# A change to a kernel

A Trainium2 kernel in raw Bass for eight cores. Each change is traced through the code before it is run; then its result is given, and at the end why.

## The inputs

From the reference program:

~~~python
kernel_name = 'mk_dlrm_tower_d1_rec_r8_9a5cf5'
~~~

The reference program's inputs, by name, type and shape, before any split over the cores:

~~~text
dense_ctx: float32 [512, 16]
ids: int32 [512, 48]
tbl_0: float32 [125000, 32]
tbl_1: float32 [1250, 32]
tbl_2: float32 [1000, 32]
tbl_3: float32 [1000, 32]
tbl_4: float32 [125000, 32]
tbl_5: float32 [1250, 32]
tbl_6: float32 [1250, 32]
tbl_7: float32 [1250, 32]
tbl_8: float32 [1250, 32]
tbl_9: float32 [12500, 32]
tbl_10: float32 [1000, 32]
tbl_11: float32 [1250, 32]
tbl_12: float32 [1250, 32]
tbl_13: float32 [1250, 32]
tbl_14: float32 [1000, 32]
tbl_15: float32 [12500, 32]
tbl_16: float32 [12500, 32]
tbl_17: float32 [125000, 32]
tbl_18: float32 [1000, 32]
tbl_19: float32 [12500, 32]
tbl_20: float32 [125000, 32]
tbl_21: float32 [125000, 32]
tbl_22: float32 [12500, 32]
tbl_23: float32 [1250, 32]
tbl_24: float32 [1000, 32]
tbl_25: float32 [1000, 32]
tbl_26: float32 [1000, 32]
tbl_27: float32 [12500, 32]
tbl_28: float32 [1000, 32]
tbl_29: float32 [12500, 32]
tbl_30: float32 [1250, 32]
tbl_31: float32 [125000, 32]
tbl_32: float32 [1250, 32]
tbl_33: float32 [12500, 32]
tbl_34: float32 [1250, 32]
tbl_35: float32 [1000, 32]
tbl_36: float32 [1250, 32]
tbl_37: float32 [12500, 32]
tbl_38: float32 [1250, 32]
tbl_39: float32 [1250, 32]
tbl_40: float32 [1000, 32]
tbl_41: float32 [1000, 32]
tbl_42: float32 [12500, 32]
tbl_43: float32 [1000, 32]
tbl_44: float32 [12500, 32]
tbl_45: float32 [1000, 32]
tbl_46: float32 [1250, 32]
tbl_47: float32 [1000, 32]
W_top1: float32 [208, 512]
b_top1: float32 [512]
W_top2: float32 [512, 256]
b_top2: float32 [256]
W_top3: float32 [256, 1]
L0_rec_W0: float32 [2304, 128]
L0_rec_b0: float32 [128]
L0_rec_W1: float32 [3072, 128]
L0_rec_b1: float32 [128]
~~~

## The kernel

This version passes the check below.

~~~python
from collections import namedtuple
from contextlib import ExitStack
import numpy as np
import concourse.bass as bass
from concourse import mybir
F32 = mybir.dt.float32
F32R = mybir.dt.float32r
F16 = mybir.dt.float16
I32 = mybir.dt.int32
ALU = mybir.AluOpType
ACT = mybir.ActivationFunctionType
AX_X = mybir.AxisListType.X
CORES = 8
NF, K = 48, 32
BATCH = 512 // CORES
C0, HID = 128, 64
N = 512
TB = N // K
TILES = BATCH // TB
NB = 6
NG = 16
NJ1 = HID // NG
NFB = NF // NB
HALF = N // 2
N1, N2, ND = 512, 256, 16
M1, M2 = N1 // 128, N2 // 128
O_ROW = 64
LANES0 = O_ROW + NF
X0_ROWS = [slice(0, O_ROW), slice(O_ROW, LANES0)]
GATHERS0 = TB // 2
QUARTER = HALF // 2
FPG = 128 // TB
GATHERS = NF // FPG
IDS = GATHERS0 + (TILES - 1) * GATHERS
XLO = 64
XROWS = XLO + NF
COVER = [
    [[4, 5, 6, 7, 8, 9, 10, 11, 16, 17, 34, 35, 40, 41, 46, 47],
     [0, 1, 2, 3, 22, 23, 24, 25, 26, 27, 28, 29, 36, 37, 38, 39]],
    [[10, 11, 12, 13, 14, 15, 16, 17, 18, 19, 20, 21, 22, 23, 32, 38],
     [6, 7, 8, 9, 28, 29, 30, 31, 33, 34, 35, 36, 37, 39, 40, 41]],
    [[16, 17, 28, 29, 30, 31, 32, 33, 34, 35, 42, 43, 44, 45, 46, 47],
     [0, 1, 2, 3, 4, 5, 12, 13, 14, 15, 18, 19, 20, 21, 22, 23]],
    [[4, 5, 16, 17, 18, 19, 22, 23, 28, 29, 36, 37, 38, 39, 40, 41],
     [0, 1, 2, 3, 20, 21, 24, 25, 26, 27, 42, 43, 44, 45, 46, 47]],
    [[2, 4, 5, 10, 11, 12, 23, 25, 28, 29, 30, 31, 32, 33, 34, 35],
     [0, 6, 7, 8, 9, 13, 14, 15, 16, 17, 22, 24, 26, 27, 40, 41]],
    [[10, 11, 18, 19, 20, 21, 22, 23, 34, 35, 42, 43, 44, 45, 46, 47],
     [0, 1, 2, 3, 4, 5, 12, 14, 17, 30, 31, 32, 33, 38, 40, 41]],
    [[10, 11, 12, 13, 14, 15, 16, 17, 28, 29, 34, 35, 40, 41, 46, 47],
     [4, 5, 24, 25, 26, 27, 30, 31, 32, 33, 36, 37, 38, 39, 42, 43]],
    [[6, 7, 8, 9, 10, 11, 22, 23, 24, 25, 26, 27, 28, 29, 46, 47],
     [0, 1, 2, 3, 4, 5, 36, 37, 38, 39, 40, 41, 42, 43, 44, 45]],
]
NI0 = (NB, 4)
CH0, CH1 = sum(NI0), NB * NJ1
SEL_A1, SEL_A0, SEL_B = 0, NJ1, NJ1 + 2
NSEL = SEL_B + NB
W_LOTS = [[slice(0, NB), slice(NB, CH0)], [slice(NB * j, NB * (j + 1)) for j in range(NJ1)]]
B_PARTS = [(0, 3), (3, NB)]
WARM_UP = 11
Step = namedtuple("Step", "q layer tile j half D P F")
def make_steps():
    plan = [
        (0, 0, 0, 0, 2, 0, 4), (0, 0, 1, 0, 2, 0, 2), (0, 0, 0, 1, 0, 3, 3), (0, 0, 1, 1, 0, 2, 2),
        (1, 0, 0, 0, 0, 3, 3), (1, 0, 1, 0, 0, 3, 3), (1, 0, 0, 1, 0, 3, 3), (1, 0, 1, 1, 0, 3, 3),
    ]
    layer_1 = [
        [None, None, (1, 3, 2), (1, 3, 2)],
        [(1, 3, 2), (1, 3, 2), (2, 3, 1), (1, 3, 2)],
        [(0, 4, 2), (1, 4, 1), (2, 3, 1), (0, 4, 2)],
        [(0, 4, 2), (1, 4, 1), (2, 3, 1), (2, 2, 2)],
    ]
    layer_0 = [(1, 3, 2), (1, 2, 1)]
    plan += [(0, 1, j, None, *layer_0[j]) for j in range(2)]
    plan += [(1, 0, j, None, *layer_1[0][j]) for j in range(2, NJ1)]
    for t in range(1, TILES):
        if t < TILES - 1:
            plan += [(0, t + 1, j, None, *layer_0[j]) for j in range(2)]
        plan += [(1, t, j, None, *layer_1[t][j]) for j in range(NJ1)]
    return [Step(q, *p) for q, p in enumerate(plan)]
STEPS = make_steps()
for _s in STEPS:
    assert _s.F >= 1 and _s.D + _s.P + _s.F == (NB if _s.layer else NI0[_s.j])
assert not STEPS[0].P
D_MOST, P_MOST, F_MOST = 2, 4, 2
DEPTH = 3
B_SLOTS = 3
GATHERS_FIRST = 3
GATHER_AFTER = (2, 3, 3, 6, 8, 9, 10, 11, 12)
assert GATHERS_FIRST + len(GATHER_AFTER) == (TILES - 2) * GATHERS
SPLIT_LOTS = [[slice(lot.start, lot.stop - min(s.F for s in STEPS if (s.layer, s.j) == (layer, j)))
               for j, lot in enumerate(lots)] for layer, lots in enumerate(W_LOTS)]
def find(layer, tile, j, half=None):
    return next(s for s in STEPS if (s.layer, s.tile, s.j) == (layer, tile, j) and s.half in (None, half))
def before(kind, q):
    return sum({"D": s.D, "P": s.P, "F": s.F}[kind] for s in STEPS[:max(q, 0)])
def steps_with(kind, q):
    return sum({"D": s.D, "P": s.P}[kind] > 0 for s in STEPS[:max(q + 1, 0)])
def lots_of(count):
    return [slice(i, min(i + 2, count)) for i in range(0, count, 2)]
def product_lots(s):
    return lots_of(s.P) if s.P == P_MOST else [slice(0, s.P)]
def cols(s):
    return (0, N) if s.half is None else (s.half * HALF, HALF)
def closes(s):
    return s.j == (NJ1 - 1 if s.layer else len(NI0) - 1)
A_DEPTH = 3
MAKE = {s.q: (s.q - A_DEPTH, 0) for s in STEPS}
MAKE[find(0, 0, 1, 1).q] = (0, 2)
MAKE[find(1, 0, 0, 0).q] = (find(0, 0, 0, 1).q, 5)
MAKE[find(1, 0, 0, 1).q] = (find(1, 0, 0, 0).q, 5)
MAKE[find(0, 1, 0).q] = (find(1, 0, 0, 1).q, 2)
for _t in range(1, TILES):
    for _s in (find(0, _t, 0), find(1, _t, 0)):
        MAKE[_s.q] = max(MAKE[_s.q], (_s.q - A_DEPTH, 4))
for _s in STEPS[A_DEPTH + 1:]:
    MAKE[_s.q] = max(MAKE[_s.q], MAKE[_s.q - 1])
RELU_0_AFTER = {t: find(0, t, 1).q + 2 for t in range(1, TILES)}
RELU_1_AFTER = [find(1, t, NJ1 - 1).q + 2 for t in range(TILES - 1)]
SPLIT_K_IN = {t: find(0, t, 1).q + 3 for t in range(1, TILES)}
SPLIT_X_AFTER = {t: (find(1, 0, 0, 0) if t == 1 else STEPS[find(0, t, 0).q - 3]) for t in range(1, TILES)}
def pair_lanes():
    rows = np.full((2, CH0, 128), -1)
    done = set()
    for j in range(2):
        for i in range(NI0[j]):
            for big_f in range(len(COVER)):
                for lane, g in enumerate(COVER[big_f][j]):
                    f = NB * big_f + i
                    if (min(f, g), max(f, g)) in done:
                        continue
                    done.add((min(f, g), max(f, g)))
                    rows[0, NB * j + i, NFB * lane + big_f] = f * NF + g
                    if f != g:
                        rows[1, NB * j + i, NFB * lane + big_f] = g * NF + f
    assert len(done) == NF * (NF + 1) // 2
    return rows
def selections():
    a0 = np.zeros((128, 2, 128), np.float32)
    a1 = np.zeros((128, NJ1, 128), np.float32)
    b = np.zeros((128, NB, 128), np.float32)
    for lane in range(128):
        big_g, big_f = divmod(lane, NFB)
        for j in range(2):
            g = COVER[big_f][j][big_g]
            a0[[g, XLO + g], j, lane] = 1
        for j in range(NJ1):
            a1[[NJ1 * big_g + j, HID + NJ1 * big_g + j], j, lane] = 1
        for i in range(NB):
            b[[NB * big_f + i, O_ROW + NB * big_f + i], i, lane] = 1
    return np.concatenate([a1, a0, b], axis=1).reshape(128, -1).astype(np.float16)
def tower_kernel(nc, tables, ids, select, w0_fg, w0_gf, w1, bias, dense_t, wt1, bt1, wt2, bt2, wt3, y):
    with ExitStack() as ctx:
        def sb(name, shape, dt):
            return ctx.enter_context(nc.sbuf_tensor(name, shape, dt))
        def bank(name):
            return ctx.enter_context(nc.psum_tensor(name, [128, N], F32))
        def sem(name):
            return ctx.enter_context(nc.semaphore(name))
        ids_and_bases = sb("ids_and_bases", [128, 2, IDS], I32)
        rows = sb("rows", [128, IDS], I32)
        x0 = sb("x0", [128, HALF], F32)
        gathered = sb("gathered", [128, TILES - 1, GATHERS * K], F32)
        x_raw = sb("x_raw", [NF, 2, N], F32)
        x_dram = [nc.dram_tensor(f"x_{t}", (GATHERS, FPG, TB, K), F32, kind="Internal").ap() for t in range(TILES)]
        x_stack = sb("x_stack", [128, 2, N], F32R)
        k_stack = sb("k_stack", [128, 2, N], F32R)
        sel = sb("sel", [128, SEL_B, 128], F32R)
        B = sb("B", [128, B_SLOTS, NB, N], F32)
        at = (nc.sbuf_base + 31) // 32 * 32
        c_p = sb("c_p", [128, DEPTH, P_MOST * N], F32)
        lo_p = nc.alloc_sbuf_tensor_at("lo_p", [128, DEPTH, P_MOST * N], F32R, offset=at)
        c_f = sb("c_f", [128, DEPTH, F_MOST * N], F32)
        hi_p = sb("hi_p", [128, DEPTH, P_MOST * N], F32R)
        hi_d = sb("hi_d", [128, DEPTH, D_MOST * N], F32R)
        lo_d = sb("lo_d", [128, DEPTH, D_MOST * N], F32R)
        w_full = [sb("w0_full", [128, CH0, C0], F32), sb("w1_full", [128, CH1, C0], F32)]
        w_hi = [sb("w0_hi", [128, CH0, C0], F32R), sb("w1_hi", [128, CH1, C0], F32R)]
        w_lo = [sb("w0_lo", [128, CH0, C0], F32R), sb("w1_lo", [128, CH1, C0], F32R)]
        biases = sb("biases", [128, 2 + M1 + M2], F32)
        r1 = sb("r1", [128, N], F32)
        s0 = sb("s0", [128, BATCH], F32)
        s1 = sb("s1", [128, BATCH], F32)
        wt1_sb = w_full[0][:].rearrange("p c n -> p (c n)")[:, 0:2 * N1].rearrange("p (c n) -> p c n", c=2)
        wt2_sb = sb("wt2_sb", [128, M1, N2], F32)
        wt3_sb = sb("wt3_sb", [128, M2], F32)
        h1 = sb("h1", [128, M1, BATCH], F32)
        h2 = sb("h2", [128, M2, BATCH], F32)
        y_sb = sb("y_sb", [1, BATCH], F32)
        flat_p = c_p[:].rearrange("p a n -> p (a n)")
        sel_raw = flat_p[:, 0:NSEL * 64].bitcast(F16).rearrange("p (s l) -> p s l", s=NSEL)
        gf_raw = flat_p[:, NSEL * 64:NSEL * 64 + CH0 * C0].rearrange("p (s l) -> p s l", s=CH0)
        x0_parts = hi_p[:, 0, 0:4 * HALF].rearrange("p (t h n) -> p t h n", t=2, h=2)
        sel_b0 = hi_p[:, 0, 4 * HALF:4 * HALF + NB * 128].rearrange("p (s l) -> p s l", s=NB)
        z0 = [bank("z0_even"), bank("z0_odd")]
        z1 = bank("z1")
        A = [bank(f"A_{i}") for i in range(A_DEPTH)]
        c_d = [bank("c_d_even"), bank("c_d_odd")]
        b_banks = [A[2], z0[1], z1]
        last = STEPS[-1].q
        h1_banks = [A[(last - 1) % A_DEPTH], A[(last - 2) % A_DEPTH], z1, z0[1]]
        h2_banks = [A[last % A_DEPTH], c_d[0]]
        y_bank = c_d[1]
        def sums_of(s):
            c, n = cols(s)
            if s.layer and s.tile == TILES - 1:
                return [(z[:, 0:HALF], slice(half * HALF, (half + 1) * HALF)) for half, z in enumerate((z0[1], z0[0]))]
            if s.layer:
                return [(z1[:, c:c + n], slice(0, n))]
            return [(z0[s.half if s.tile == 0 else (s.tile + 1) % 2][:, c:c + n], slice(0, n))]
        def part(buffer, s, count, depth=DEPTH):
            n = cols(s)[1]
            return buffer[:, s.q % depth, 0:count * n].rearrange("p (c n) -> p c n", n=n)
        ids_in = sem("ids_in")
        sel_in = sem("sel_in")
        w0_in = [sem(f"w0_in_{j}") for j in range(2)]
        w1_in = [sem(f"w1_in_{j}") for j in range(NJ1)]
        bias_in = sem("bias_in")
        mlp_in = sem("mlp_in")
        dense_in = sem("dense_in")
        rows_ready = sem("rows_ready")
        x0_in = [sem(f"x0_in_{half}") for half in range(2)]
        x0_hi = sem("x0_hi")
        x0_lo = sem("x0_lo")
        b0_psum = sem("b0_psum")
        b0_ready = sem("b0_ready")
        gather_done = [sem(f"gather_done_{t}") for t in range(TILES)]
        x_hi = sem("x_hi")
        x_lo = sem("x_lo")
        x_raw_out = [sem(f"x_raw_out_{t}") for t in range(TILES)]
        x_in = [sem(f"x_in_{t}") for t in range(TILES)]
        B_in = [[sem(f"B_in_{t}_{p}") for p in range(len(B_PARTS))] for t in range(TILES)]
        zeroed = sem("zeroed")
        x0_zeroed = sem("x0_zeroed")
        sel_b0_ready = sem("sel_b0_ready")
        sel_ready = sem("sel_ready")
        w0_summed = sem("w0_summed")
        w_hi_ready = [sem("w0_hi_ready"), sem("w1_hi_ready")]
        w_lo_ready = [sem("w0_lo_ready"), sem("w1_lo_ready")]
        A_ready = sem("A_ready")
        prod_d = sem("prod_d")
        prod_p = sem("prod_p")
        prod_f = sem("prod_f")
        hi_d_ready = sem("hi_d_ready")
        hi_p_ready = sem("hi_p_ready")
        lo_d_ready = sem("lo_d_ready")
        lo_p_ready = sem("lo_p_ready")
        used_f = sem("used_f")
        used_d = sem("used_d")
        used_p = sem("used_p")
        half_summed = sem("half_summed")
        relu0 = sem("relu0")
        relu1 = sem("relu1")
        k_hi = sem("k_hi")
        k_lo = sem("k_lo")
        sum0 = sem("sum0")
        sum1 = sem("sum1")
        h1_psum = sem("h1_psum")
        h1_ready = [sem("h1_ready_act"), sem("h1_ready_dve")]
        h2_psum = sem("h2_psum")
        h2_ready = [sem("h2_ready_act"), sem("h2_ready_dve")]
        y_psum = sem("y_psum")
        y_ready = sem("y_ready")
        y_out = sem("y_out")
        block = ctx.enter_context(nc.Block())
        def relus_before(tile, half=None):
            return (half or 0) if tile == 0 else tile + 1
        def wait_summed(eng, s):
            assert s.P or s.D
            if s.P:
                eng.wait_ge(used_p, steps_with("P", s.q))
            else:
                eng.wait_ge(used_d, steps_with("D", s.q))
        def wait_f_free(eng, s):
            if s.q >= DEPTH:
                eng.wait_ge(used_f, s.q - DEPTH + 1)
        def wait_d_free(eng, s):
            if steps_with("D", s.q - DEPTH):
                eng.wait_ge(used_d, steps_with("D", s.q - DEPTH))
        def wait_p_free(eng, s):
            if steps_with("P", s.q - DEPTH):
                eng.wait_ge(used_p, steps_with("P", s.q - DEPTH))
        @block.sync
        def _(sp):
            sp.dma_start(ids_and_bases[:], ids.rearrange("p (h i) -> p h i", h=2)).then_inc(ids_in, 16)
            sp.dma_start(sel_raw, select.rearrange("p (s l) -> p s l", s=NSEL)).then_inc(sel_in, 16)
            for j, lot in enumerate(W_LOTS[0]):
                sp.dma_start(w_full[0][:, lot, :], w0_fg[:, lot, :]).then_inc(w0_in[j], 16)
                sp.dma_start(gf_raw[:, lot, :], w0_gf[:, lot, :]).then_inc(w0_in[j], 16)
            sp.dma_start(biases[:, 0:2], bias).then_inc(bias_in, 16)
            for j, lot in enumerate(W_LOTS[1]):
                if j in (1, 2):
                    sp.wait_ge(x0_in[j - 1], 16 * (GATHERS0 // 2))
                sp.dma_start(w_full[1][:, lot, :], w1[:, lot, :]).then_inc(w1_in[j], 16)
            def send_x(t):
                sp.wait_ge(gather_done[t], 16 * GATHERS)
                sp.dma_start(x_dram[t].rearrange("j f b k -> (f b) j k"),
                             gathered[:, t - 1, :].rearrange("p (j k) -> p j k", k=K)).then_inc(x_raw_out[t], 16)
            def load_raw(t):
                sp.wait_ge(x_raw_out[t], 16)
                if t >= 3:
                    sp.wait_ge(x_lo, t - 2)
                sp.dma_start(x_raw[:, t % 2, :], x_dram[t].rearrange("j f b k -> (j f) (b k)")).then_inc(x_in[t], 16)
            def load_B(t, p):
                lo, hi = B_PARTS[p]
                if t >= B_SLOTS:
                    sp.wait_ge(prod_f, find(1, t - B_SLOTS, NJ1 - 1).q + 1)
                sp.dma_start(B[:, t % B_SLOTS, lo:hi, :], x_dram[t].rearrange("j f b k -> (j f) (b k)")
                             .rearrange("(o F i) n -> o F i n", i=NB, o=1)[:, :, lo:hi, :]
                             .to_broadcast([NG, NFB, hi - lo, N])).then_inc(B_in[t][p], 16)
            def place(t):
                send_x(t)
                load_raw(t)
                load_B(t, 0)
                load_B(t, 1)
            place(1)
            sp.wait_ge(zeroed, 2)
            sp.dma_start(s0[0:ND, :], dense_t).then_inc(dense_in, 16)
            sp.dma_start(biases[:, 2:2 + M1], bt1).then_inc(mlp_in, 16)
            sp.dma_start(biases[:, 2 + M1:2 + M1 + M2], bt2).then_inc(mlp_in, 16)
            sp.dma_start(wt2_sb[:], wt2.rearrange("(c p) n -> p c n", p=128)).then_inc(mlp_in, 16)
            sp.dma_start(wt3_sb[:], wt3).then_inc(mlp_in, 16)
            for t in range(2, TILES):
                place(t)
            sp.wait_ge(used_f, find(0, TILES - 1, 1).q + 1)
            sp.dma_start(wt1_sb, wt1.rearrange("(c p) n -> p c n", p=128)).then_inc(mlp_in, 16)
            sp.wait_ge(y_ready, 1)
            sp.dma_start(y, y_sb[:]).then_inc(y_out, 16)
            sp.wait_ge(y_out, 16)
        @block.gpsimd
        def _(pool):
            pool.memset(x0_parts[0:O_ROW, :, :, QUARTER:].bitcast(F32), 0.0).then_inc(x0_zeroed, 1)
            pool.wait_ge(x0_zeroed, 1)
            pool.memset(x0_parts[O_ROW:, :, :, 0:QUARTER].bitcast(F32), 0.0).then_inc(x0_zeroed, 1)
            pool.wait_ge(x0_zeroed, 2)
            pool.wait_ge(ids_in, 16)
            pool.tensor_tensor(rows[:], ids_and_bases[:, 0, :], ids_and_bases[:, 1, :], ALU.add).then_inc(rows_ready, 1)
            pool.wait_ge(rows_ready, 1)
            for g in range(GATHERS0):
                pool.indirect_dma_start(x0[0:LANES0, g * K:(g + 1) * K], None, tables,
                                        bass.IndirectOffsetOnAxis(rows[0:LANES0, g:g + 1], 0)
                                        ).then_inc(x0_in[g // (GATHERS0 // 2)], 16)
            def gather(t, j):
                at = GATHERS0 + (t - 1) * GATHERS + j
                pool.indirect_dma_start(gathered[:, t - 1, j * K:(j + 1) * K], None, tables,
                                        bass.IndirectOffsetOnAxis(rows[:, at:at + 1], 0)
                                        ).then_inc(gather_done[t], 16)
            def lo_parts(s):
                for lot in lots_of(s.P):
                    pool.wait_ge(hi_p_ready, before("P", s.q) + lot.stop)
                    pool.tensor_tensor(part(lo_p, s, s.P)[:, lot, :], part(c_p, s, s.P)[:, lot, :],
                                       part(hi_p, s, s.P)[:, lot, :].bitcast(F32),
                                       ALU.subtract).then_inc(lo_p_ready, lot.stop - lot.start)
            def split_x(t):
                pool.wait_ge(lo_p_ready, before("P", SPLIT_X_AFTER[t].q + 1))
                pool.wait_ge(x_hi, t)
                pool.tensor_tensor(x_stack[XLO:XROWS, t % 2, :], x_raw[:, t % 2, :],
                                   x_stack[0:NF, t % 2, :].bitcast(F32), ALU.subtract).then_inc(x_lo, 1)
                pool.wait_ge(x_lo, t)
            for j in range(GATHERS):
                gather(1, j)
            later = [(t, j) for t in range(2, TILES) for j in range(GATHERS)]
            for _ in range(GATHERS_FIRST):
                gather(*later.pop(0))
            for s in STEPS:
                if s.P:
                    lo_parts(s)
                for t in SPLIT_X_AFTER:
                    if s == SPLIT_X_AFTER[t]:
                        split_x(t)
                for _ in range(GATHER_AFTER.count(s.q)):
                    gather(*later.pop(0))
        @block.scalar
        def _(act):
            act.wait_ge(sel_in, 16)
            act.activation(sel[:], sel_raw[:, 0:SEL_B], ACT.Copy).then_inc(sel_ready, 1)
            def hi_weights(layer, j):
                lot = SPLIT_LOTS[layer][j]
                if layer:
                    act.wait_ge(w1_in[j], 16)
                else:
                    act.wait_ge(w0_summed, j + 1)
                act.activation(w_hi[layer][:, lot, :], w_full[layer][:, lot, :],
                               ACT.Copy).then_inc(w_hi_ready[layer], 1)
            def x0_hi_part(half):
                act.wait_ge(x0_in[half], 16 * (GATHERS0 // 2))
                for e, rows_of in enumerate(X0_ROWS):
                    act.activation(x0_parts[rows_of, half, 0, e * QUARTER:(e + 1) * QUARTER],
                                   x0[rows_of, half * QUARTER:(half + 1) * QUARTER], ACT.Copy).then_inc(x0_hi, 1)
            def copy_b0(half):
                for pair in range(NB // 2):
                    n = half * (NB // 2) + pair
                    act.wait_ge(b0_psum, n + 1)
                    act.activation(B[:, 0, 2 * pair:2 * pair + 2, half * HALF:(half + 1) * HALF],
                                   b_banks[n % 3][:].rearrange("p (i n) -> p i n", i=2), ACT.Copy).then_inc(b0_ready, 1)
            def split_x(t):
                act.wait_ge(x_in[t], 16)
                act.wait_ge(zeroed, 1)
                if t >= 3:
                    act.wait_ge(A_ready, find(0, t - 2, 1).q + 1)
                act.activation(x_stack[0:NF, t % 2, :], x_raw[:, t % 2, :], ACT.Copy).then_inc(x_hi, 1)
            def hi_parts_d(s):
                n = cols(s)[1]
                if s.D:
                    wait_d_free(act, s)
                for d in range(s.D):
                    g = before("D", s.q) + d
                    act.wait_ge(prod_d, g + 1)
                    act.activation(part(hi_d, s, s.D)[:, d, :], c_d[g % 2][:, 0:n], ACT.Copy).then_inc(hi_d_ready, 1)
            def hi_parts_p(s):
                if s.q == DEPTH:
                    act.wait_ge(A_ready, find(0, 0, 1, 1).q + 1)
                wait_p_free(act, s)
                for lot in lots_of(s.P):
                    made = next(made for made in product_lots(s) if made.stop >= lot.stop)
                    act.wait_ge(prod_p, before("P", s.q) + made.stop)
                    act.activation(part(hi_p, s, s.P)[:, lot, :], part(c_p, s, s.P)[:, lot, :],
                                   ACT.Copy).then_inc(hi_p_ready, lot.stop - lot.start)
            def relu_0(t, half=None):
                last = find(0, t, len(NI0) - 1, half)
                c, n = cols(last)
                wait_summed(act, last)
                if t >= 2:
                    act.wait_ge(A_ready, find(1, t - 2, NJ1 - 1).q + 1)
                z = sums_of(last)[0][0]
                act.activation(k_stack[0:HID, t % 2, c:c + n], z[0:HID], ACT.Relu,
                               bias=biases[0:HID, 0:1]).then_inc(k_hi, 1)
                act.wait_ge(k_hi, relus_before(t, half) + 1)
                act.activation(z, z, ACT.Relu, bias=biases[:, 0:1]).then_inc(relu0, 1)
            def relu_1(t, half=None):
                if half == 0:
                    act.wait_ge(half_summed, 1)
                else:
                    wait_summed(act, find(1, t, NJ1 - 1))
                if t:
                    act.wait_ge(sum1, t)
                sums, at = sums_of(find(1, t, NJ1 - 1))[half or 0]
                act.activation(r1[:, at], sums, ACT.Relu, bias=biases[:, 1:2]).then_inc(relu1, 1)
            hi_weights(0, 0)
            hi_weights(0, 1)
            x0_hi_part(0)
            hi_weights(1, 0)
            copy_b0(0)
            x0_hi_part(1)
            act.wait_ge(bias_in, 16)
            def after(s):
                if s == find(0, 0, 0, 0):
                    hi_weights(1, 1)
                    copy_b0(1)
                if s == find(0, 0, 1, 0):
                    hi_weights(1, 2)
                if s == find(0, 0, 0, 1):
                    relu_0(0, 0)
                if s == find(0, 0, 1, 1):
                    hi_weights(1, 3)
                if s == find(1, 0, 0, 0):
                    relu_0(0, 1)
                for t in range(TILES - 1):
                    if s.q == RELU_1_AFTER[t]:
                        relu_1(t)
            for s in STEPS:
                hi_parts_d(s)
                if s.P:
                    hi_parts_p(s)
                for t in SPLIT_X_AFTER:
                    if s == SPLIT_X_AFTER[t]:
                        split_x(t)
                for t in RELU_0_AFTER:
                    if s.q == RELU_0_AFTER[t]:
                        relu_0(t)
                after(s)
            relu_1(TILES - 1, 0)
            relu_1(TILES - 1, 1)
            act.wait_ge(mlp_in, 16 * 5)
            for m in range(0, M1, 2):
                act.wait_ge(h1_psum, m + 1)
                act.activation(h1[:, m, :], h1_banks[m][:, 0:BATCH], ACT.Relu,
                               bias=biases[:, 2 + m:3 + m]).then_inc(h1_ready[0], 1)
            act.wait_ge(h2_psum, 1)
            act.activation(h2[:, 0, :], h2_banks[0][:, 0:BATCH], ACT.Relu,
                           bias=biases[:, 2 + M1:3 + M1]).then_inc(h2_ready[0], 1)
            act.wait_ge(y_psum, 1)
            act.activation(y_sb[:], y_bank[0:1, 0:BATCH], ACT.Copy).then_inc(y_ready, 1)
        @block.vector
        def _(dve):
            dve.memset(x_stack[32:64].bitcast(F32), 0.0).then_inc(zeroed, 1)
            dve.memset(s0[0:HID, :], 0.0).then_inc(zeroed, 1)
            def sum_w0(j):
                lot = W_LOTS[0][j]
                dve.wait_ge(w0_in[j], 16 * 2)
                dve.tensor_tensor(w_full[0][:, lot, :], w_full[0][:, lot, :], gf_raw[:, lot, :],
                                  ALU.add).then_inc(w0_summed, 1)
            def lo_weights(layer, j):
                lot = SPLIT_LOTS[layer][j]
                if not layer:
                    dve.wait_ge(w0_summed, j + 1)
                dve.wait_ge(w_hi_ready[layer], j + 1)
                dve.tensor_tensor(w_lo[layer][:, lot, :], w_full[layer][:, lot, :], w_hi[layer][:, lot, :].bitcast(F32),
                                  ALU.subtract).then_inc(w_lo_ready[layer], 1)
            def x0_lo_part(half):
                for e, rows_of in enumerate(X0_ROWS):
                    dve.wait_ge(x0_hi, 2 * half + e + 1)
                    here = slice(e * QUARTER, (e + 1) * QUARTER)
                    dve.tensor_tensor(x0_parts[rows_of, half, 1, here],
                                      x0[rows_of, half * QUARTER:(half + 1) * QUARTER],
                                      x0_parts[rows_of, half, 0, here].bitcast(F32), ALU.subtract).then_inc(x0_lo, 1)
            def wait_B(s, upto):
                if s.tile == 0:
                    dve.wait_ge(b0_ready, (s.half or 0) * (NB // 2) + (upto + 1) // 2 if s.layer == 0 else NB)
                    return
                for p, (lo, hi) in enumerate(B_PARTS):
                    if upto > lo:
                        dve.wait_ge(B_in[s.tile][p], 16)
            def products(s):
                c, n = cols(s)
                dve.wait_ge(A_ready, s.q + 1)
                a = A[s.q % A_DEPTH][:, 0:n]
                wide = a.rearrange("p (o n) -> p o n", o=1)
                for d in range(s.D):
                    g = before("D", s.q) + d
                    wait_B(s, s.P + d + 1)
                    if g >= 2:
                        dve.wait_ge(lo_d_ready, g - 1)
                    dve.tensor_tensor(c_d[g % 2][:, 0:n], B[:, s.tile % B_SLOTS, s.P + d, c:c + n], a,
                                      ALU.mult).then_inc(prod_d, 1)
                if s.P:
                    wait_B(s, s.P)
                    wait_p_free(dve, s)
                    for lot in product_lots(s):
                        count = lot.stop - lot.start
                        dve.tensor_tensor(part(c_p, s, s.P)[:, lot, :], B[:, s.tile % B_SLOTS, lot, c:c + n],
                                          wide.to_broadcast([128, count, n]), ALU.mult).then_inc(prod_p, count)
                for t in SPLIT_K_IN:
                    if s.q == SPLIT_K_IN[t]:
                        split_k(t)
                wait_B(s, s.D + s.P + s.F)
                wait_f_free(dve, s)
                dve.tensor_tensor(part(c_f, s, s.F), B[:, s.tile % B_SLOTS, s.D + s.P:s.D + s.P + s.F, c:c + n],
                                  wide.to_broadcast([128, s.F, n]), ALU.mult).then_inc(prod_f, 1)
            def lo_parts_d(s):
                n = cols(s)[1]
                if s.D:
                    wait_d_free(dve, s)
                for d in range(s.D):
                    g = before("D", s.q) + d
                    dve.wait_ge(hi_d_ready, g + 1)
                    dve.tensor_tensor(part(lo_d, s, s.D)[:, d, :], c_d[g % 2][:, 0:n],
                                      part(hi_d, s, s.D)[:, d, :].bitcast(F32), ALU.subtract).then_inc(lo_d_ready, 1)
            def split_k(t, half=None):
                last = find(0, t, len(NI0) - 1, half)
                c, n = cols(last)
                dve.wait_ge(relu0, relus_before(t, half) + 1)
                dve.tensor_tensor(k_stack[HID:, t % 2, c:c + n], sums_of(last)[0][0][0:HID],
                                  k_stack[0:HID, t % 2, c:c + n].bitcast(F32),
                                  ALU.subtract).then_inc(k_lo, 1)
            def sum_0(t, half=None):
                last = find(0, t, len(NI0) - 1, half)
                c, n = cols(last)
                dve.wait_ge(relu0, relus_before(t, half) + 1)
                dve.tensor_reduce(s0[HID:, t * TB + c // K:t * TB + (c + n) // K],
                                  sums_of(last)[0][0][HID:].rearrange("p (b k) -> p b k", k=K),
                                  AX_X, ALU.add).then_inc(sum0, 1)
            def sum_1(t, half=None):
                first, n = (0, N) if half is None else (half * HALF, HALF)
                dve.wait_ge(relu1, t + (half or 0) + 1)
                dve.tensor_reduce(s1[:, t * TB + first // K:t * TB + (first + n) // K],
                                  r1[:, first:first + n].rearrange("p (b k) -> p b k", k=K),
                                  AX_X, ALU.add).then_inc(sum1, 1)
            dve.wait_ge(sel_in, 16)
            dve.tensor_copy(sel_b0, sel_raw[:, SEL_B:]).then_inc(sel_b0_ready, 1)
            sum_w0(0)
            sum_w0(1)
            lo_weights(0, 0)
            lo_weights(0, 1)
            x0_lo_part(0)
            lo_weights(1, 0)
            def after(s):
                if s == find(0, 0, 1, 1):
                    split_k(0, 0)
                    sum_0(0, 0)
                    lo_weights(1, 2)
                if s == find(1, 0, 1, 0):
                    split_k(0, 1)
                    lo_weights(1, 3)
                if s == find(1, 0, 0, 1):
                    sum_0(0, 1)
                for t in range(TILES - 1):
                    if s.q == RELU_1_AFTER[t] + 1:
                        sum_1(t)
                if s.layer and s.j == 0 and 0 < s.tile < TILES - 1:
                    sum_0(s.tile)
                if s.q == SPLIT_K_IN[TILES - 1]:
                    sum_0(TILES - 1)
            for s in STEPS:
                products(s)
                if s == STEPS[0]:
                    x0_lo_part(1)
                if s == STEPS[1]:
                    lo_weights(1, 1)
                lo_parts_d(s)
                after(s)
            sum_1(TILES - 1, 0)
            sum_1(TILES - 1, 1)
            dve.wait_ge(mlp_in, 16 * 5)
            for m in range(1, M1, 2):
                dve.wait_ge(h1_psum, m + 1)
                dve.tensor_scalar(h1[:, m, :], h1_banks[m][:, 0:BATCH], biases[:, 2 + m:3 + m], 0.0,
                                  ALU.add, ALU.max).then_inc(h1_ready[1], 1)
            dve.wait_ge(h2_psum, 2)
            dve.tensor_scalar(h2[:, 1, :], h2_banks[1][:, 0:BATCH], biases[:, 3 + M1:4 + M1], 0.0,
                              ALU.add, ALU.max).then_inc(h2_ready[1], 1)
        @block.tensor
        def _(pe):
            def from_x0(out, which, half):
                matrix = sel[0:LANES0, which, :] if which < SEL_B else sel_b0[0:LANES0, which - SEL_B, :]
                for h in range(2):
                    last = pe.matmul(out, matrix, x0_parts[0:LANES0, half, h, :], start=h == 0, stop=h == 1)
                return last
            def make_A(s):
                if s.q >= A_DEPTH:
                    pe.wait_ge(prod_f, s.q - A_DEPTH + 1)
                out = A[s.q % A_DEPTH]
                c, n = cols(s)
                if s.layer:
                    pe.wait_ge(k_lo, relus_before(s.tile, s.half if s.tile == 0 and s.half is not None else 1) + 1)
                    pe.matmul(out[:, 0:n], sel[:, SEL_A1 + s.j, :], k_stack[:, s.tile % 2, c:c + n],
                              start=True, stop=True).then_inc(A_ready, 1)
                elif s.tile == 0:
                    pe.wait_ge(x0_lo, 2 * s.half + 2)
                    from_x0(out[:, 0:n], SEL_A0 + s.j, s.half).then_inc(A_ready, 1)
                else:
                    pe.wait_ge(x_lo, s.tile)
                    pe.matmul(out[:], sel[0:XROWS, SEL_A0 + s.j, :], x_stack[0:XROWS, s.tile % 2, :],
                              start=True, stop=True).then_inc(A_ready, 1)
            def make_b0(half, pairs):
                pe.wait_ge(x0_lo, 2 * half + 2)
                for pair in pairs:
                    n = half * (NB // 2) + pair
                    if n >= 3:
                        pe.wait_ge(b0_ready, n - 2)
                    for i in range(2):
                        last = from_x0(b_banks[n % 3][:, i * HALF:(i + 1) * HALF], SEL_B + 2 * pair + i, half)
                    last.then_inc(b0_psum, 1)
            def chunks(s, between):
                w_of, hi_of, lo_of = w_full[s.layer], w_hi[s.layer], w_lo[s.layer]
                opens = s.j == 0 and not (s.layer and s.half == 1)
                rounds = [[sums] for sums in sums_of(s)] if s == STEPS[-1] else [sums_of(s)]
                def add(sums, weight, products, start=False, stop=False):
                    for z, at in sums:
                        last = pe.matmul(z, weight, products[:, at], start=start, stop=stop)
                    return last
                for sums in rounds:
                    used_up = sums is rounds[-1]
                    pe.wait_ge(prod_f, s.q + 1)
                    for f in range(s.F):
                        last = add(sums, w_of[:, NB * s.j + s.D + s.P + f, :], part(c_f, s, s.F)[:, f, :],
                                   start=opens and f == 0)
                        if used_up and f == s.F - 1:
                            last.then_inc(used_f, 1)
                        between()
                    pe.wait_ge(w_lo_ready[s.layer], s.j + 1)
                    for first, count, hi, lo, ready, n_before, used in (
                            (s.P, s.D, hi_d, lo_d, lo_d_ready, before("D", s.q), used_d),
                            (0, s.P, hi_p, lo_p, lo_p_ready, before("P", s.q), used_p)):
                        for i in range(count):
                            pe.wait_ge(ready, n_before + i + 1)
                            w = NB * s.j + first + i
                            ends = i == count - 1
                            add(sums, hi_of[:, w, :], part(hi, s, count)[:, i, :])
                            add(sums, hi_of[:, w, :], part(lo, s, count)[:, i, :])
                            last = add(sums, lo_of[:, w, :], part(hi, s, count)[:, i, :],
                                       stop=closes(s) and ends and (first == 0 or not s.P))
                            if ends and used_up:
                                last.then_inc(used, 1)
                            between()
                    if not used_up:
                        last.then_inc(half_summed, 1)
            def h1_of_s0(m):
                pe.matmul(h1_banks[m][:, 0:BATCH], wt1_sb[:, 0, m * 128:(m + 1) * 128], s0[:], start=True, stop=False)
            def start_mlp():
                pe.wait_ge(sum0, relus_before(TILES))
                pe.wait_ge(zeroed, 2)
                pe.wait_ge(dense_in, 16)
                pe.wait_ge(mlp_in, 16 * 5)
                pe.wait_ge(relu0, relus_before(TILES))
                pe.wait_ge(relu1, TILES - 1)
                pe.wait_ge(prod_f, len(STEPS) - 1)
                for m in range(M1 - 1):
                    h1_of_s0(m)
            pe.wait_ge(sel_ready, 1)
            for _ in range(WARM_UP):
                pe.matmul(A[0][:], sel[:, 0, :], sel[:, 0:N // 128, :].rearrange("p s l -> p (s l)"),
                          start=True, stop=True)
            pe.wait_ge(sel_b0_ready, 1)
            pe.wait_ge(x0_zeroed, 2)
            make_b0(0, [0])
            make_A(STEPS[0])
            make_b0(0, range(1, NB // 2))
            make_A(STEPS[1])
            for s in STEPS:
                if s.layer == 0 and s.j == 0:
                    if s.tile:
                        held = 1 if s.tile == 1 else relus_before(s.tile - 1)
                        pe.wait_ge(k_lo, held)
                        pe.wait_ge(sum0, held)
                    elif s.half:
                        pe.wait_ge(b0_ready, NB)
                if s.layer and s.j == 0 and s.half != 1:
                    if s.tile == 0:
                        pe.wait_ge(b0_ready, NB)
                    elif s.tile < TILES - 1:
                        pe.wait_ge(relu1, s.tile)
                    else:
                        pe.wait_ge(k_lo, relus_before(TILES))
                        pe.wait_ge(sum0, relus_before(TILES))
                done = [0]
                def between():
                    if (s.q, done[0]) == (0, 1):
                        make_b0(1, range(NB // 2))
                    if (s.q, done[0]) == (0, 2):
                        pe.wait_ge(b0_ready, NB // 2 + 1)
                        make_A(STEPS[2])
                    for target in STEPS:
                        if target.q >= A_DEPTH and MAKE[target.q] == (s.q, done[0]):
                            make_A(target)
                    done[0] += 1
                between()
                chunks(s, between)
            start_mlp()
            pe.wait_ge(relu1, TILES)
            h1_of_s0(M1 - 1)
            pe.wait_ge(sum1, TILES + 1)
            for m in range(M1):
                pe.matmul(h1_banks[m][:, 0:BATCH], wt1_sb[:, 1, m * 128:(m + 1) * 128], s1[:], start=False,
                          stop=True).then_inc(h1_psum, 1)
            pe.wait_ge(lo_d_ready, before("D", len(STEPS)))
            pe.wait_ge(prod_f, len(STEPS))
            for c in range(M1):
                pe.wait_ge(h1_ready[c % 2], c // 2 + 1)
                for m in range(M2):
                    last = pe.matmul(h2_banks[m][:, 0:BATCH], wt2_sb[:, c, m * 128:(m + 1) * 128], h1[:, c, :],
                                     start=c == 0, stop=c == M1 - 1)
                    if c == M1 - 1:
                        last.then_inc(h2_psum, 1)
            for m in range(M2):
                pe.wait_ge(h2_ready[m], 1)
                last = pe.matmul(y_bank[0:1, 0:BATCH], wt3_sb[:, m:m + 1], h2[:, m, :], start=m == 0, stop=m == M2 - 1)
            last.then_inc(y_psum, 1)
def kernel(**inputs):
    import concourse.bacc as _bacc
    from concourse.bass_utils import run_bass_kernel_spmd as _run
    tables = [np.asarray(inputs[f"tbl_{f}"]) for f in range(NF)]
    sizes = [t.shape[0] for t in tables]
    starts = np.concatenate([[0], np.cumsum(sizes)[:-1]]).astype(np.int32)
    def by_lane(a):
        quarters = a[:TB].reshape(2, 2, GATHERS0 // 2, NF).transpose(1, 3, 0, 2).reshape(2, NF, GATHERS0)
        fill = O_ROW - NF
        first = np.concatenate([quarters[0], quarters[0, :fill], quarters[1], quarters[1, :fill]])
        rest = a[TB:].reshape(TILES - 1, TB, GATHERS, FPG).transpose(3, 1, 0, 2).reshape(128, -1)
        return np.concatenate([first, rest], axis=1)
    fg, gf = pair_lanes()
    w0 = np.asarray(inputs["L0_rec_W0"])
    w0 = np.concatenate([w0, np.zeros((1, C0), w0.dtype)])
    w1 = np.asarray(inputs["L0_rec_W1"]).reshape(NFB, NB, NG, NJ1, C0)
    wt1 = np.asarray(inputs["W_top1"])
    nz = HID + C0
    arrays = {
        "tables": np.concatenate(tables),
        "select": selections(),
        "w0_fg": w0[fg.T],
        "w0_gf": w0[gf.T],
        "w1": w1.transpose(2, 0, 3, 1, 4).reshape(128, CH1, C0),
        "bias": np.stack([np.asarray(inputs["L0_rec_b0"]), np.asarray(inputs["L0_rec_b1"])], axis=1),
        "wt1": np.concatenate([wt1[nz:], np.zeros((HID - ND, N1), wt1.dtype), wt1[:HID], wt1[HID:nz]]),
        "bt1": np.asarray(inputs["b_top1"]).reshape(M1, 128).T,
        "wt2": np.asarray(inputs["W_top2"]),
        "bt2": np.asarray(inputs["b_top2"]).reshape(M2, 128).T,
        "wt3": np.asarray(inputs["W_top3"]).reshape(M2, 128).T,
    }
    arrays = {name: np.ascontiguousarray(a) for name, a in arrays.items()}
    ids, dense = np.asarray(inputs["ids"]), np.asarray(inputs["dense_ctx"])
    bases = by_lane(np.broadcast_to(starts, (BATCH, NF)))
    per_core = []
    for core in range(CORES):
        own = slice(core * BATCH, (core + 1) * BATCH)
        per_core.append({"ids": np.ascontiguousarray(np.concatenate([by_lane(ids[own]), bases], axis=1)),
                         "dense_t": np.ascontiguousarray(dense[own].T)})
    nc = _bacc.Bacc("TRN2", target_bir_lowering=False, num_devices=1)
    args = {}
    for name, a in {**arrays, **per_core[0]}.items():
        args[name] = nc.dram_tensor(name, a.shape, mybir.dt.from_np(a.dtype), kind="ExternalInput").ap()
    args["y"] = nc.dram_tensor("y", (BATCH, 1), F32, kind="ExternalOutput").ap().rearrange("b o -> o b")
    tower_kernel(nc, **args)
    r = _run(nc, [{**arrays, **own} for own in per_core], core_ids=list(range(CORES)))
    return np.concatenate([r.results[core]["y"] for core in range(CORES)])
~~~

## The check

Each version is built for the chip and then run in the instruction-level simulator with its race detector on. The run must end, and the outputs must be finite and agree with the reference within bounds. A version can fail by a data race, a semaphore race, a deadlock, NaN or inf, wrong values, a read of memory that it has not written, or a refusal by the build. The simulator fills memory that was never written with NaN and refuses most reads of bytes that still belong to an earlier tile.

## Change 1, to the kernel above

~~~diff
--- before.py
+++ after.py
@@ -58,6 +58,8 @@
 NSEL = SEL_B + NB
 W_LOTS = [[slice(0, NB), slice(NB, CH0)], [slice(NB * j, NB * (j + 1)) for j in range(NJ1)]]
 B_PARTS = [(0, 3), (3, NB)]
+SENT = [(1, t, j) for t in range(1, TILES) for j in range(NJ1 if t < TILES - 1 else 2)] + [(1, 0, 2), (1, 0, 3)]
+SENT_DEPTH = 2
 WARM_UP = 11
 Step = namedtuple("Step", "q layer tile j half D P F")
 def make_steps():
@@ -99,8 +101,20 @@
     return sum({"D": s.D, "P": s.P}[kind] > 0 for s in STEPS[:max(q + 1, 0)])
 def lots_of(count):
     return [slice(i, min(i + 2, count)) for i in range(0, count, 2)]
+def sent_lot(s):
+    return slice(s.P - 2, s.P) if (s.layer, s.tile, s.j) in SENT else None
+def sent_before(q):
+    return sum(sent_lot(s) is not None for s in STEPS[:max(q, 0)])
+def sent_step(n):
+    return [s.q for s in STEPS if sent_lot(s)][n]
+def pool_before(q):
+    return before("P", q) - 2 * sent_before(q)
 def product_lots(s):
+    if sent_lot(s):
+        return [sent_lot(s)] + lots_of(s.P - 2)
     return lots_of(s.P) if s.P == P_MOST else [slice(0, s.P)]
+def hi_lots(s):
+    return product_lots(s) if sent_lot(s) else lots_of(s.P)
 def cols(s):
     return (0, N) if s.half is None else (s.half * HALF, HALF)
 def closes(s):
@@ -172,6 +186,7 @@
         c_p = sb("c_p", [128, DEPTH, P_MOST * N], F32)
         lo_p = nc.alloc_sbuf_tensor_at("lo_p", [128, DEPTH, P_MOST * N], F32R, offset=at)
         c_f = sb("c_f", [128, DEPTH, F_MOST * N], F32)
+        lo_sent = sb("lo_sent", [128, SENT_DEPTH, 2 * N], F32R)
         hi_p = sb("hi_p", [128, DEPTH, P_MOST * N], F32R)
         hi_d = sb("hi_d", [128, DEPTH, D_MOST * N], F32R)
         lo_d = sb("lo_d", [128, DEPTH, D_MOST * N], F32R)
@@ -246,6 +261,8 @@
         hi_p_ready = sem("hi_p_ready")
         lo_d_ready = sem("lo_d_ready")
         lo_p_ready = sem("lo_p_ready")
+        minus_ready = sem("minus_ready")
+        lo_p_sent = sem("lo_p_sent")
         used_f = sem("used_f")
         used_d = sem("used_d")
         used_p = sem("used_p")
@@ -347,13 +364,19 @@
                                         bass.IndirectOffsetOnAxis(rows[:, at:at + 1], 0)
                                         ).then_inc(gather_done[t], 16)
             def lo_parts(s):
-                for lot in lots_of(s.P):
-                    pool.wait_ge(hi_p_ready, before("P", s.q) + lot.stop)
+                if sent_lot(s):
+                    n = sent_before(s.q)
+                    pool.wait_ge(minus_ready, n + 1)
+                    pool.dma_start(lo_sent[:, n % SENT_DEPTH, :].bitcast(F32),
+                                   part(c_p, s, s.P)[:, sent_lot(s), :].rearrange("p c n -> p (c n)"),
+                                   accum_op=ALU.add).then_inc(lo_p_sent, 16)
+                for lot in lots_of(s.P - 2 if sent_lot(s) else s.P):
+                    pool.wait_ge(hi_p_ready, before("P", s.q) + (2 if sent_lot(s) else 0) + lot.stop)
                     pool.tensor_tensor(part(lo_p, s, s.P)[:, lot, :], part(c_p, s, s.P)[:, lot, :],
                                        part(hi_p, s, s.P)[:, lot, :].bitcast(F32),
                                        ALU.subtract).then_inc(lo_p_ready, lot.stop - lot.start)
             def split_x(t):
-                pool.wait_ge(lo_p_ready, before("P", SPLIT_X_AFTER[t].q + 1))
+                pool.wait_ge(lo_p_ready, pool_before(SPLIT_X_AFTER[t].q + 1))
                 pool.wait_ge(x_hi, t)
                 pool.tensor_tensor(x_stack[XLO:XROWS, t % 2, :], x_raw[:, t % 2, :],
                                    x_stack[0:NF, t % 2, :].bitcast(F32), ALU.subtract).then_inc(x_lo, 1)
@@ -412,11 +435,20 @@
                 if s.q == DEPTH:
                     act.wait_ge(A_ready, find(0, 0, 1, 1).q + 1)
                 wait_p_free(act, s)
-                for lot in lots_of(s.P):
-                    made = next(made for made in product_lots(s) if made.stop >= lot.stop)
-                    act.wait_ge(prod_p, before("P", s.q) + made.stop)
+                done = before("P", s.q)
+                for lot in hi_lots(s):
+                    done += lot.stop - lot.start
+                    made = next(made for made in product_lots(s) if made.start <= lot.start and made.stop >= lot.stop)
+                    act.wait_ge(prod_p, done + made.stop - lot.stop)
                     act.activation(part(hi_p, s, s.P)[:, lot, :], part(c_p, s, s.P)[:, lot, :],
                                    ACT.Copy).then_inc(hi_p_ready, lot.stop - lot.start)
+                    if lot == sent_lot(s):
+                        n = sent_before(s.q)
+                        if n >= SENT_DEPTH:
+                            act.wait_ge(used_p, steps_with("P", sent_step(n - SENT_DEPTH)))
+                        act.activation(lo_sent[:, n % SENT_DEPTH, :],
+                                       part(c_p, s, s.P)[:, lot, :].rearrange("p c n -> p (c n)"),
+                                       ACT.Copy, scale=-1.0).then_inc(minus_ready, 1)
             def relu_0(t, half=None):
                 last = find(0, t, len(NI0) - 1, half)
                 c, n = cols(last)
@@ -642,6 +674,10 @@
                     for i in range(2):
                         last = from_x0(b_banks[n % 3][:, i * HALF:(i + 1) * HALF], SEL_B + 2 * pair + i, half)
                     last.then_inc(b0_psum, 1)
+            def lo_of_chunk(s, lo, count, i):
+                if lo is lo_p and sent_lot(s) and i >= s.P - 2:
+                    return lo_sent[:, sent_before(s.q) % SENT_DEPTH, (i - s.P + 2) * N:(i - s.P + 3) * N]
+                return part(lo, s, count)[:, i, :]
             def chunks(s, between):
                 w_of, hi_of, lo_of = w_full[s.layer], w_hi[s.layer], w_lo[s.layer]
                 opens = s.j == 0 and not (s.layer and s.half == 1)
@@ -662,13 +698,17 @@
                     pe.wait_ge(w_lo_ready[s.layer], s.j + 1)
                     for first, count, hi, lo, ready, n_before, used in (
                             (s.P, s.D, hi_d, lo_d, lo_d_ready, before("D", s.q), used_d),
-                            (0, s.P, hi_p, lo_p, lo_p_ready, before("P", s.q), used_p)):
+                            (0, s.P, hi_p, lo_p, lo_p_ready, pool_before(s.q), used_p)):
                         for i in range(count):
-                            pe.wait_ge(ready, n_before + i + 1)
+                            if first == 0 and sent_lot(s) and i >= s.P - 2:
+                                pe.wait_ge(hi_p_ready, before("P", s.q) + 2)
+                                pe.wait_ge(lo_p_sent, 16 * (sent_before(s.q) + 1))
+                            else:
+                                pe.wait_ge(ready, n_before + i + 1)
                             w = NB * s.j + first + i
                             ends = i == count - 1
                             add(sums, hi_of[:, w, :], part(hi, s, count)[:, i, :])
-                            add(sums, hi_of[:, w, :], part(lo, s, count)[:, i, :])
+                            add(sums, hi_of[:, w, :], lo_of_chunk(s, lo, count, i))
                             last = add(sums, lo_of[:, w, :], part(hi, s, count)[:, i, :],
                                        stop=closes(s) and ends and (first == 0 or not s.P))
                             if ends and used_up:
~~~

### Trace

1. Hunks in order.
 - `SENT`, `SENT_DEPTH = 2`: twelve layer-1 steps are named.
 - Helpers `sent_lot`, `sent_before`, `sent_step`, `pool_before`, `hi_lots`; `product_lots` puts the sent lot first.
 - New SBUF buffer `lo_sent` [128, 2, 1024] F32R.
 - New semaphores `minus_ready`, `lo_p_sent`.
 - Pool `lo_parts`: an accumulating DMA from `c_p` onto `lo_sent`, then subtracts for the other P-2 chunks; `split_x` waits on `pool_before`.
 - ACT `hi_parts_p`: new lot order, and a negated copy into `lo_sent`.
 - PE: `lo_of_chunk`, a changed count on `lo_p_ready`, new waits on `hi_p_ready` and `lo_p_sent`.

2. Which steps are sent? The plan gives q 0-7 for the halves, 8-9 for (0,1,j), 10-11 for (1,0,2) and (1,0,3), 12-13 for (0,2,j), 14-17 for tile 1, 18-19 for (0,3,j), 20-23 for tile 2, 24-27 for tile 3. Sent: 10, 11, 14, 15, 16, 17, 20, 21, 22, 23, 24, 25. P is 3 or 4 at each, so `slice(s.P - 2, s.P)` is valid, and all have `half` None, so n = 512 matches the 1024-column slot.

3. Space. `lo_sent` adds 2·1024·4 = 8192 bytes. With 32-byte padding: up to `sel` 19040; `B` 36864 gives 55904; `c_p` 24576 gives 80480 (`lo_p` is placed at the same offset); `c_f` 12288 gives 92768; `lo_sent` gives 100960; `hi_p` 24576, `hi_d` and `lo_d` 12288 each give 150112; weights 52224 give 202336; biases to `y_sb` add 8512, making 210848. The SBUF page of the Trainium skill leaves about 208 KiB, 212992 bytes, after descriptor scratch. About 2 KiB remain, less whatever lies below the first allocation, which is not printed.

4. Do the product and hi counts agree? P = 3: DVE makes (1,3) then (0,1), incrementing by 2 then 1. ACT: first lot `done` = before+2, `made` = (1,3), wait before+2; second lot (0,1) is not covered by (1,3) since 1 > 0, so wait before+3. P = 4: before+2 and before+4. An unsent P = 3 step: lot (0,2) waits before+2+3-2 = before+3, as the single product requires. The counts hold.

5. Pool subtracts wait for `hi_p_ready` at before+2+lot.stop: 3 for P = 3, 4 for P = 4, which is after the hi part they read. They add P-2 to `lo_p_ready`. PE waits `pool_before(s.q) + i + 1` only for i < P-2. At q = 14, `sent_before` is 2, so `pool_before` drops 4, exactly what steps 10 and 11 left out. `split_x(3)` follows q = 15 and waits for `pool_before(16)`, all already issued on Pool. Matched.

6. Are the values right? ACT writes `scale=-1.0` Copy into F32R, giving -hi; the DMA adds c, leaving c - hi. The Pool queue is where accumulation is allowed, by the DMA page. The destination is bitcast to F32 and the source is F32, so no cast is asked for. A builder rule on unrounded F32R operands is not visible in the printed lines; the Trainium skill does not say.

7. Slot reuse. At n ≥ 2 ACT waits `used_p` for `sent_step(n - 2)`. PE puts `used_p` on the last chunk, which is the sent one, after its `lo_p_sent` wait. The next negated copy and the next products in that `c_p` slot therefore follow that wait. Whether that wait proves the DMA landed is left to step 9.

8. Could the new ACT wait deadlock? The tight cases are two steps back: q = 16 waits for 14, 17 for 15, 22 for 20, 23 for 21, 24 for 22, 25 for 23. PE at 14 needs `relu1` ≥ 1, given by ACT at q = 13. PE at (15,4) makes A for 18, needing `x_lo` 3; Pool gives it after q = 15, with `x_hi` from ACT in q = 15. PE at 20 needs `relu1` ≥ 2, from ACT at 19. PE at (21,4) needs `k_lo` 5, from DVE inside products(22), fed by ACT `relu_0(3)` at 21; DVE's products(22) needs nothing that ACT does at 23. Each need lies before the blocked ACT point, so no cycle appears.

9. Does the `lo_p_sent` wait identify its DMA? Every sent DMA ends with `.then_inc(lo_p_sent, 16)` on one semaphore, and PE waits `16 * (sent_before(s.q) + 1)`. At q = 10, n = 0, PE waits 16; at q = 11, n = 1, it waits 32. Can DMA 1 be issued while DMA 0 is in flight? Pool's DMA 0 waits `minus_ready` 1. Pool then does the subtract for q = 10, waiting only on `hi_p_ready`, then waits `minus_ready` 2 and issues DMA 1. ACT raises `minus_ready` to 2 after prod_p of q = 11 and `used_p` through q = 8; the `n >= SENT_DEPTH` wait is skipped at n = 1. None of these waits on `lo_p_sent`, nor on PE finishing q = 10. Both DMAs can be in flight.

10. The DMA page states that a DMA's 16 increments come separately from up to 16 engines and that two in-flight DMAs sharing a semaphore can satisfy a wait for the first through early completions of the second; it asks for one semaphore per in-flight slot. Here PE's wait for 16 can be met by, say, 15 increments of DMA 0 and one of DMA 1. PE would then read 128-partition `lo_sent` slot 0 while one engine's share still holds -hi.

11. Middle and last trips. At n = 4 (q = 16) ACT waits for q = 14, so DMA 4 is held behind PE's wait for n = 2, but not behind n = 3. At n = 11 (q = 25) the held wait is n = 9, and DMA 10 may still be running. So depth 2 limits overlap to two, which is still enough to mix increments. The other partial DMA counts do not have this form: `x_in`, `x_raw_out`, `B_in`, `w1_in` have a semaphore per transfer, while `x0_in`, `gather_done`, `mlp_in` and `w0_in` are waited at their group total.

12. Weighing. The counts, slots, values and order close; space fits narrowly. What does not close is the shared `lo_p_sent`: some waits of 16(n+1) can be met by increments of DMA n or DMA n+1, with no ordering between them. The stale read of `lo_sent` is the consequence of that wait, so a semaphore race is expected to be reported first. A refusal over the F32 write into an F32R operand is the lesser possibility.

Verdict before the run: it fails with a semaphore race (chance of passing: 13 in 100).

### Result

The version failed with a semaphore race.

~~~text
SemaphoreRace: PE (I-1297) waits for semaphore $158 lo_p_sent >= 16, which can be met by Pool (I-213) (incremented it to 16) and also by Pool (I-220) (incremented it to 32): on hardware the wait may pass after either.
~~~

## Trying a fix

Steps 9 and 10 found it: I-1297 is the PE wait for 16 at q = 10, I-220 the second sent DMA, reaching 32 on the same `lo_p_sent`. A repair must give each `lo_sent` slot its own semaphore and count its trips.

~~~diff
--- before.py
+++ after.py
@@ -263,5 +263,5 @@
         lo_p_ready = sem("lo_p_ready")
         minus_ready = sem("minus_ready")
-        lo_p_sent = sem("lo_p_sent")
+        lo_p_sent = [sem(f"lo_p_sent_{i}") for i in range(SENT_DEPTH)]
         used_f = sem("used_f")
         used_d = sem("used_d")
@@ -370,5 +370,5 @@
                     pool.dma_start(lo_sent[:, n % SENT_DEPTH, :].bitcast(F32),
                                    part(c_p, s, s.P)[:, sent_lot(s), :].rearrange("p c n -> p (c n)"),
-                                   accum_op=ALU.add).then_inc(lo_p_sent, 16)
+                                   accum_op=ALU.add).then_inc(lo_p_sent[n % SENT_DEPTH], 16)
                 for lot in lots_of(s.P - 2 if sent_lot(s) else s.P):
                     pool.wait_ge(hi_p_ready, before("P", s.q) + (2 if sent_lot(s) else 0) + lot.stop)
@@ -703,5 +703,6 @@
                             if first == 0 and sent_lot(s) and i >= s.P - 2:
                                 pe.wait_ge(hi_p_ready, before("P", s.q) + 2)
-                                pe.wait_ge(lo_p_sent, 16 * (sent_before(s.q) + 1))
+                                n = sent_before(s.q)
+                                pe.wait_ge(lo_p_sent[n % SENT_DEPTH], 16 * (n // SENT_DEPTH + 1))
                             else:
                                 pe.wait_ge(ready, n_before + i + 1)
~~~

DMA n + 2 is the next on its slot's semaphore. It waits for `minus_ready`, which ACT raises only after `used_p` of sent step n, and PE raises that after its wait for DMA n. The six trips per slot end at 96, matching `n // SENT_DEPTH + 1`. One semaphore is added and no SBUF. The waits showed no cycle in the trace; a later fault in values or in the F32R accumulation remains the smaller risk. Chance of passing: 88 in 100.

The patched version passed the check.

The run confirms that the error is gone, and no later fault shows; the patched version was not run on a chip. The patch cures the fault and keeps both DMAs in flight, at the price of one more semaphore. "A repair must give each `lo_sent` slot its own semaphore" is too strong: a Pool wait for `16 * n` on the one `lo_p_sent` before DMA n would also do, without the overlap. No hunk was tested alone.

## Why change 1 failed

The DMA page of the Trainium skill gives the rule: a DMA's 16 increments come from engines that finish independently, so two DMAs in flight on one semaphore can fill a wait early. It reports stale reads on trn2. A chip could be harmed here: PE could read `lo_sent` slot 0 partly holding -hi (not run). Before the change Pool's own subtracts raised `lo_p_ready`, with no DMA on that path.

The trace in hindsight. The forecast of the race was right. Steps 9 and 10 decided it, and both hold. Step 11's bound of two is too strong for the failing version: it takes PE's wait for DMA n as proof that DMA n landed, which steps 7 and 10 do not grant, so DMA n+2 could start while an engine of DMA n still writes. With one semaphore per slot the bound holds, which is why two semaphores suffice. Step 6 left open a builder refusal of the F32 write into an F32R operand, and step 3 left open the bytes below the first allocation; the patched version keeps both and builds, which closes them for the build. Its run also ends, which bears out step 8 on deadlock, in the simulator only.

To carry over. When several DMAs raise one semaphore and a wait counts only some of them, check that each DMA it does not count is ordered after that wait or after the increments that the wait counts. If one is not, add that order, or give each in-flight slot its own semaphore and check that the next DMA on it is ordered in the same way.
